# A change to a kernel

A Trainium2 kernel in raw Bass. Each change is traced through the code before it is run; then its result is given, and at the end why.

## The inputs

From the reference program:

~~~python
kernel_name = 'mk_conv_preact_d4_conv_nchw64_3fa3f0'
~~~

The reference program's inputs, by name, type and shape:

~~~text
x: float32 [32, 64, 112, 112]
L0_conv_weight: float32 [64, 64, 3, 3]
L0_conv_alpha: float32 [64, 1, 1]
L1_conv_weight: float32 [64, 64, 64, 64, 2]
L2_conv_weight: float32 [64, 64, 7, 7]
L2_conv_bias: float32 [64]
L3_conv_qkv_w: float32 [192, 64]
L3_conv_qkv_b: float32 [192]
L3_conv_proj_w: float32 [64, 64]
L3_conv_proj_b: float32 [64]
L3_conv_scale: float32 [1, 1, 64]
L3_conv_pos_enc: float32 [1, 64, 64]
L3_conv_dwc_w: float32 [8, 1, 5, 5]
L3_conv_dwc_b: float32 [8]
~~~

## The kernel

This version passes the check below. Parts that the changes do not touch are left out, as marked.

~~~python
from contextlib import ExitStack
import numpy as np
import concourse.bass as bass
from concourse import mybir
ALU = mybir.AluOpType
ACT = mybir.ActivationFunctionType
AX = mybir.AxisListType
F32 = mybir.dt.float32
F16 = mybir.dt.float16
BF16 = mybir.dt.bfloat16
P = 128
C = 64
# ... lines 13 to 73 left out
        for odd in range(2):
# ... lines 75 to 683 left out
                if ky >= 2:
                    pe.wait_ge(split, ky - 1)
                for t in range(TAPS):
                    ins = pe.transpose(ps[0:C, 3 * (ky % 2) + t // 8, C * (t % 8):C * (t % 8) + C],
                                       parts[:, :, ky, t], to["ident"][0:C, 0:C])
                ins.then_inc(turned, 1)
            pe.wait_ge(put, 1)
            pe.matmul(ps[0:C, 7, 0:1], to["wproj"][0:C], sbias[0:C], start=True, stop=True, skip_group_check=True)
            pe.matmul(ps[C:P, 7, 0:1], to["wproj"][0:C], sbias[0:C], start=True, stop=True, skip_group_check=True
                      ).then_inc(bias_sum, 1)
        @block.vector
        def _(dve):
            done = Count()
            dve.wait_ge(loaded, 16 * len(LOADS))
            by_head = lambda m: m.rearrange("p (h d) -> p d h", h=WS)
            by_place = lambda m: m.rearrange("p (d h) -> p d h", h=WS)
            dve.tensor_copy(by_place(pw_turned[:]), by_head(pw[:])).then_inc(reordered, 1)
            dve.tensor_reduce(top[:], conv_w[:].rearrange("p c t -> p (c t)"), AX.X, ALU.max,
                              apply_absolute_value=True).then_inc(dve_at, 1)
            dve.wait_ge(dve_at, done.next())
            dve.tensor_scalar(top[:], top[:], 1e-30, None, ALU.max).then_inc(dve_at, 1)
            dve.wait_ge(dve_at, done.next())
            dve.reciprocal(up[:], top[:]).then_inc(dve_at, 1)
            dve.wait_ge(dve_at, done.next())
            dve.tensor_scalar(to["unscale"][:], top[:], 1.0 / 256, None, ALU.mult)
            dve.tensor_scalar(conv_w[:], conv_w[:], up[:], 256.0, ALU.mult, ALU.mult).then_inc(dve_at, 1)
            dve.wait_ge(dve_at, done.next())
            h = conv_w[0:C].rearrange("o c (y x) -> o c y x", y=7)
            tap = {(kind, f): parts[:, :, :, FIRST_TAP[p]:FIRST_TAP[p] + n] for p, (kind, f, n) in enumerate(PRODUCTS)}
            for x, there in ((0, tap["a", 0][..., 0]), (4, tap["a", 0][..., 1]), (2, tap["c", 0][..., 0]),
                             (6, tap["c", 0][..., 1]), (1, tap["a", 2][..., 0]), (5, tap["a", 2][..., 1]),
                             (3, tap["c", 2][..., 0]), (5, tap["o", 2][..., 1]), (6, tap["c", 1][..., 1])):
                dve.tensor_copy(there, h[:, :, :, x])
            for x, y, there in ((0, 2, tap["o", 0][..., 0]), (4, 6, tap["o", 0][..., 1]), (1, 3, tap["o", 2][..., 0]),
                                (0, 1, tap["a", 1][..., 0]), (4, 5, tap["a", 1][..., 1]), (2, 3, tap["c", 1][..., 0])):
                ins = dve.tensor_tensor(there, h[:, :, :, x], h[:, :, :, y], ALU.add)
            ins.then_inc(dve_at, 1)
            dve.wait_ge(dve_at, done.next())
            for t in range(2):
                ins = dve.tensor_tensor(tap["o", 1][..., t], tap["a", 1][..., t], tap["c", 1][..., t], ALU.add)
            ins.then_inc(scaled_up, 1)
            dve.wait_ge(soft_done, 1)
            dve.scalar_tensor_tensor(soft[:], scale[:], 0.0, soft[:], ALU.max, ALU.add).then_inc(dve_at, 1)
            dve.wait_ge(dve_at, done.next())
            dve.reciprocal(inv_sc[:], soft[:]).then_inc(dve_at, 1)
            dve.wait_ge(dve_at, done.next())
            dve.tensor_tensor(qkvb[:, C:2 * C], qkvb[:, C:2 * C], pos[:], ALU.add).then_inc(dve_at, 1)
            dve.wait_ge(dve_at, done.next())
            for k in range(2):
                dve.tensor_tensor(to["bqk"][:, k], qkvb[:, C * k:C * k + C], inv_sc[:], ALU.mult)
            dve.tensor_copy(by_place(to["bv"][:]), by_head(qkvb[:, 2 * C:3 * C]))
            dve.tensor_scalar(to["epsc"][:], inv_sc[:], EPS, None, ALU.mult)
            dve.wait_ge(turned, 1)
            dve.wait_ge(cleared, 1)
            for r in range(2):
                rows = slice(C * r, C * r + C)
                for k in range(2):
                    dve.tensor_tensor(to["wqkv"][rows, k], ps[0:C, 7, C * k:C * k + C], inv_sc[0:C], ALU.mult)
                dve.tensor_copy(by_place(to["wqkv"][rows, 2]), by_head(ps[0:C, 7, P:P + C]))
                ins = dve.tensor_copy(to["wproj"][rows], ps[0:C, 7, P + C:2 * P])
            ins.then_inc(put, 1)
            for ky in range(7):
                dve.wait_ge(high_put, ky + 1)
                for q in range(2):
                    ins = dve.tensor_tensor(place(1, ky, q), turned_taps(ky), place(0, ky, q), ALU.subtract)
                ins.then_inc(split, 1)
            for t in range(25):
                for d in range(SPREAD_DVE):
                    if t == 0:
                        ins = dve.tensor_scalar(to["spread"][:, d], taps[:, t], stencil[:, d, t:t + 1], None, ALU.mult)
                    else:
                        ins = dve.scalar_tensor_tensor(to["spread"][:, d], taps[:, t], stencil[:, d, t:t + 1],
                                                       to["spread"][:, d], ALU.mult, ALU.add)
                ins.then_inc(dve_at, 1)
                dve.wait_ge(dve_at, done.next())
            dve.wait_ge(bias_sum, 1)
            dve.tensor_tensor(to["pbias"][:], ps[:, 7, 0:1], pb[:], ALU.add)
PIECES = (14, 26, 38, 52, 72, 112, 188, 204)
AHEAD = 112
FIRST_PIECES = (24, 40, 56, 72, 90, 138, 196, 204)
# ... lines 764 to 777 stand in the diff
        for odd in range(2):
            image(2 * t + (1 + odd), 1 - odd, True, True)
    start()
    image(0, 0, False, True)
    pairs(eng, images, step)
    image(images - 1, 1, True, False)
    last(images)
def large_conv_and_attention(nc, B, args, cst, x1, yf, out):
    with ExitStack() as keep:
        sb = lambda name, shape, dt=F32: keep.enter_context(nc.sbuf_tensor("c_" + name, shape, dt))
        ident = sb("ident", [P, P])
        group = sb("group", [P, P])
        head = sb("head", [P, HEADS])
        inv_h = sb("inv_h", [P, 2, H])
        inv_w = sb("inv_w", [P, W])
        wst = sb("wst", [P, 2, 4, TAPS, 2, C], F16)
        unscale = sb("unscale", [P, 1])
        cbias = sb("cbias", [P, 1])
        wqkv = sb("wqkv", [P, 3, C])
        wproj = sb("wproj", [P, C])
        bqk = sb("bqk", [P, 2, C])
        bv = sb("bv", [P, C])
        epsc = sb("epsc", [P, C])
        spread = sb("spread", [P, WS, P])
        pbias = sb("pbias", [P, 1])
        prepare_weights(nc, args, cst, dict(
            ident=ident, group=group, head=head, inv_h=inv_h, inv_w=inv_w, wst=wst, unscale=unscale,
            cbias=cbias, wqkv=wqkv, wproj=wproj, bqk=bqk, bv=bv, epsc=epsc, spread=spread, pbias=pbias))
        sem = lambda name: keep.enter_context(nc.semaphore("c_" + name))
        ps = keep.enter_context(nc.psum_tensor("c_ps", [P, 8, BANK], F32))
        xr = sb("xr", [P, 2, J, W])
        ys = sb("ys", [P, C, FP // 2])
        xp_all = sb("xp", [P, 2 * 9 * (RING + 3) * PW], F16)
        xp = xp_all[:].rearrange("p (s k j w) -> p s k j w", s=2, k=9, j=RING + 3)
        tn = sb("tn", [P, 2, SLOTS, ROWS, PW])
        z_low = sb("z_low", [P, Z_LOW, C])
        z_high = tn[:].rearrange("p b s j w -> p (b s j w)")[:, 0:(H - Z_LOW) * C].rearrange("p (h c) -> p h c", c=C)
        spare = ys[:].rearrange("p o w -> p (o w)")
        x1_last = spare[:, 0:8 * W].rearrange("p (j w) -> p j w", j=8)
        bs = sb("bs", [P, 3, NQ])
        sm = sb("sm", [P, 2, NQ])
        bn2 = sb("bn2", [P, CHUNKS, 6])
        bn3 = sb("bn3", [P, CHUNKS, 6])
        mv = sb("mv", [P, 2])
        st = sb("st", [P, 2])
        gst = sb("gst", [P, 4])
        nrm = sb("nrm", [P, 2, 2])
        xn = sb("xn", [P, 2 * Q7, TOK])
        qk = sb("qk", [P, 2, Q7, 2, C])
        v = sb("v", [P, WS + 1, 2 * Q7, WS])
        sq = sb("sq", [P, 2, Q7, 2, C])
        cube = sb("cube", [P, Q7, 2, 2, C])
        s2 = sb("s2", [P, 2 * Q7, 2])
        s6 = sb("s6", [P, 2 * Q7, 2])
        fac = sb("fac", [P, 2 * Q7, 2])
        qt = sb("qt", [P, QTOK])
        kvm = sb("kvm", [P, 2, Q7, HEADS])
        inv = sb("inv", [P, 2, Q7, WS])
        att = qt[:].rearrange("p (q r d h) -> p q r d h", q=Q7, r=2, d=WS)
        att_t = att.rearrange("p q r d h -> p (q r) (d h)")
        dw = sq[:].rearrange("p r q k c -> p (r q k c)")[:, 0:QTOK].rearrange("p (d w h) -> p d w h", d=WS, h=WS)
        o2 = kvm[:].rearrange("p w q x -> p (w q x)")[:, 0:8 * W].rearrange("p (j x) -> p j x", j=8)
        x1_in = [sem("x1_in0"), sem("x1_in1")]
        x1_five = [sem("x1_five0"), sem("x1_five1")]
        out_done = [sem("out_done0"), sem("out_done1")]
        names = """ys_in zeros c1_done c1_taken c2_done differed padded x2_done bn_at stats_done grouped var_done std_done
            rstd_done normed normed_low hi_done lo_done prod_done b_taken t_taken added x3_done xn_done qkv_done qk_taken
            u_done u2_done s2_done q3_done k3_done u6_done s6_done ratio_at ratio_done f_done scaled dwc_done qt_done qt_taken
            kv_done kvm_done num_done den_done inv_done ones x2_stats mul_done att_done turned_back back_taken
            proj_done o2_done xo_done dw_taken bn3_done x2_copied x2_put
            c1_turned x1_end x2_moved tn_cleared""".split()
        s = type("Semaphores", (), {n: sem(n) for n in names})
        block = keep.enter_context(nc.Block())
        spans = [(ROWS * k, min(ROWS * (k + 1), J + 3)) for k in range(NCH)]
        def ring(k, odd):
            lo, hi = spans[k]
            at = (lo + ODD_AT * odd) % RING
            places = [(at, hi - lo)]
            if lo and at == 0:
                places.append((RING, 3))
# ... lines 858 to 964 left out
        def _(pe):
# ... lines 966 to 1130 left out
            def row_fill(n, odd, a, more, i):
# ... lines 1132 to 1135 left out
                elif more and a == A7 - 1:
                    c1, c2, conv = ROW6_PE[i]
# ... lines 1138 to 1146 left out
            def image(n, odd, attention, more):
# ... lines 1148 to 1162 left out
                if more:
                    conv_some(n, odd, more, turn + TURN_PE[0])
# ... lines 1165 to 1167 left out
                if attention:
                    numerator(row)
                    conv_some(n, odd, more, turn + (TURN_PE[1] if more else CONV_MMS))
                    turn_back(row)
                    conv_some(n, odd, more, turn + (TURN_PE[2] if more else CONV_MMS))
# ... lines 1173 to 1396 left out
        def _(dve):
# ... lines 1398 to 1427 left out
            def add_x2(n, odd, lo, hi, first, last):
                for i in range(lo, hi):
                    c = C2_ORDER[i]
                    if c == 0:
                        dve.wait_ge(x1_in[odd], 8 * 5 * (n + (2 - odd)))
                    if c == 10:
                        dve.wait_ge(x1_five[odd], 8 * (n + (2 - odd)))
                    if c == 12:
                        dve.wait_ge(s.x1_end, 16 * (n + 1))
                    if c not in COPIED:
                        dve.wait_ge(s.c2_done, n * CHUNKS + (i + 1))
                        dve.tensor_tensor(x2_rows(odd, c), ps[:, x2_bank(i), 0:N4], x2_rows(odd, c), ALU.add
                                          ).then_inc(s.x2_done, 1)
                for i in range(first, last):
                    x2_stats(n, odd, i)
# ... lines 1443 to 1593 left out
            def start():
                turn_c1(0, C1_DVE)
                add_x2(0, 0, 0, CHUNKS, 0, CHUNKS)
# ... lines 1597 to 1605 left out
            def turn(n, odd, attention):
                row, after = n * A7 - 1, 1 - odd
                for part in TURN_X2:
                    add_x2(n + 1, after, *part)
                dve.wait_ge(s.x2_stats, (n + 2) * CHUNKS)
                norm(0, 2 * n + 1, bn2)
                padded_low(n + 1, after, 0)
                padded_low(n + 1, after, 1)
                if attention:
                    divide(row)
                    multiply(row)
                    add_depthwise(row)
                take_t(n, odd, A7 - 1, 3)
                differ(n + 1, 0)
                differ(n + 1, 1)
                take_t(n, odd, A7 - 1, 4)
                take_t(n, odd, A7 - 1, 5)
                low_part(n + 1, after, 0)
                padded_low(n + 1, after, 2)
                low_part(n + 1, after, 1)
                for p in range(6, NP):
                    take_t(n, odd, A7 - 1, p)
                differ(n + 1, 2)
                padded_low(n + 1, after, 3)
                low_part(n + 1, after, 2)
                x3_stats(n, odd, A7 - 1)
                x3_norm(n, 2 * n + 2)
                differ(n + 1, 3)
            def image(n, odd, attention, more):
                def early(a, at):
                    if more and a == A7 - 1:
                        turn_c1(n + 1, ROW6_TURNED[at:at + 1])
                        if at == 2:
                            add_x2(n + 1, 1 - odd, *ROW6_X2[0])
                        return
                    if a == 0 and above_zero(n):
                        if at == 0:
                            low_part(n, odd, 3)
                            padded_low(n, odd, 4)
                        if at == 1:
                            differ(n, 4)
                        if at == 2:
                            low_part(n, odd, 4)
                    if at == (2 if a == 0 else 0):
                        take_t(n, odd, a, 3)
                def middle(a):
                    if more and a == A7 - 1:
                        add_x2(n + 1, 1 - odd, *ROW6_X2[1])
                        return
                    take_t(n, odd, a, 4)
                    take_t(n, odd, a, 5)
                    if more and a == A7 - 2:
                        for p in range(6, NP):
                            take_t(n, odd, a, p)
                def late(a, at):
                    if more and a == A7 - 1:
                        add_x2(n + 1, 1 - odd, *ROW6_X2[2 + at])
                    elif more and a == A7 - 2:
                        if at == 1:
                            turn_c1(n + 1, ROW5_TURNED)
                    elif at == 0:
                        take_t(n, odd, a, 6)
                        take_t(n, odd, a, 7)
                        take_t(n, odd, a, 8)
                def pad(a, what, k):
                    if what == "differ":
                        differ(n, EARLY + 2 * a + k)
                    else:
                        low_part(n, odd, EARLY + 2 * a + k)
                if attention:
                    for a in range(A7):
                        attend((n - 1) * A7 + a, a, lambda at: early(a, at), lambda: middle(a), lambda at: late(a, at),
                               lambda what, k: pad(a, what, k), lambda: x3_stats(n, odd, a - 1) if a else None)
                else:
                    for c in range(A7 - 1):
                        for p in range(NB, NP):
                            take_t(n, odd, c, p)
                        for k in range(EARLY + 2 * c, EARLY + 2 * c + 2):
                            differ(n, k)
                            low_part(n, odd, k)
                        if c:
                            x3_stats(n, odd, c - 1)
                    x3_stats(n, odd, A7 - 2)
                    turn_c1(n + 1, C1_DVE)
                    add_x2(n + 1, 1 - odd, 0, 12, 0, 12)
                if more:
                    turn(n, odd, attention)
                else:
                    row = n * A7 - 1
                    divide(row)
                    multiply(row)
                    add_depthwise(row)
                    x3_stats(n, odd, A7 - 1)
                    x3_norm(n, 2 * n + 1)
            def last(n):
                row = (n - 1) * A7
                for a in range(A7):
                    attend(row + a, a, lambda at: None, lambda: None, lambda at: None, lambda what, k: None, lambda: None)
                divide(row + A7 - 1)
                multiply(row + A7 - 1)
                add_depthwise(row + A7 - 1)
            image_steps(dve, B, start, image, last)
        @block.gpsimd
        def _(pool):
            pool.memset(tn[:], 0.0)
            pool.memset(ys[:], 0.0).then_inc(s.zeros, 1)
            pool.memset(v[:, WS], 1.0).then_inc(s.ones, 1)
            def put_x2(n, odd, i):
                if i == 0:
                    pool.wait_ge(x1_in[odd], 8 * 5 * (n + (2 - odd)))
                    pool.nop(nofuse=True)
                pool.wait_ge(s.x2_copied, n * len(COPIED) + (i + 1))
                pool.nop(nofuse=True)
                here = x2_rows(odd, COPIED[i])
                pool.tensor_tensor(here, x2_copy(i), here, ALU.add).then_inc(s.x2_put, 1)
            def clear_borders(n):
                pool.wait_ge(s.c2_done, CHUNKS * (n + 1))
                pool.nop(nofuse=True)
                pool.memset(tn[:].rearrange("p b s j w -> p (b s j) w")[:, :, 0:PW:PW - 1], 0.0).then_inc(s.tn_cleared, 1)
                pool.wait_ge(s.tn_cleared, n + 1)
                pool.nop(nofuse=True)
            def differ(n, k):
                if k >= NCH:
                    return
                lo, hi = spans[k]
                at = lambda slot: tn[:, k % 2, slot, 0:hi - lo]
                pool.wait_ge(s.normed, n * NCH + (k + 1))
                pool.nop(nofuse=True)
                if k < EARLY:
                    pool.wait_ge(s.normed_low, n * EARLY + (k + 1))
                    pool.nop(nofuse=True)
                pool.tensor_tensor(tn[:, k % 2, E_AT:E_AT + 3:2, 0:hi - lo, 1:1 + QW],
                                   tn[:, k % 2, X0_AT:SLOTS:X2_AT - X0_AT, 0:hi - lo, 1:1 + QW],
                                   at(E_AT + 1)[:, :, 1:1 + QW].unsqueeze(1).to_broadcast([P, 2, hi - lo, QW]), ALU.subtract)
                pool.tensor_tensor(at(PLANE["o"])[:, :, 1:PW], at(X2_AT)[:, :, 0:PW - 1], at(PLANE["o"] + 1)[:, :, 1:PW],
                                   ALU.subtract)
                pool.tensor_tensor(at(PLANE["o"] + 2)[:, :, 1:1 + QW], at(X0_AT)[:, :, 1:1 + QW],
                                   at(PLANE["o"] + 1)[:, :, 1:1 + QW], ALU.subtract).then_inc(s.differed, 1)
            def add_conv(n, odd, c, half):
                chunk = n * A7 + c
                here = phases(xr, odd, c)[:, 2 * half:2 * half + 2]
                apart = lambda t: t.rearrange("p (j i) -> p j i", j=CROWS)
                pool.wait_ge(s.t_taken, NT * chunk + HALVES * (half + 1))
                pool.nop(nofuse=True)
                pool.tensor_tensor(here, apart(sm[:, half]).unsqueeze(1).to_broadcast([P, 2, CROWS, QW]), here, ALU.add
                                   ).then_inc(s.added, 1)
                pool.wait_ge(s.added, 2 * chunk + (half + 1))
                pool.nop(nofuse=True)
                ins = pool.tensor_tensor(here, bs[:, 0:2].rearrange("p f (j i) -> p f j i", j=CROWS), here, ALU.add)
                if half:
                    ins.then_inc(s.x3_done, 1)
            def add_out(l, a, odd):
                pool.wait_ge(s.o2_done, l + 1)
                pool.nop(nofuse=True)
                here = xr[:, odd, 8 * a:8 * a + 8]
                pool.tensor_tensor(here, o2, here, ALU.add).then_inc(s.xo_done, 1)
            def attend(l, a, odd, before, between, after):
                before()
                pool.wait_ge(s.u2_done, l + 1)
                pool.nop(nofuse=True)
                if above_zero(l):
                    pool.wait_ge(s.qt_done, l)
                    pool.nop(nofuse=True)
                    pool.wait_ge(s.kv_done, 2 * l)
                    pool.nop(nofuse=True)
                for k, done in ((0, s.q3_done), (1, s.k3_done)):
                    pool.tensor_tensor(cube[:, :, k].rearrange("p q r c -> p r q c"), sq[:, :, :, k], qk[:, :, :, k], ALU.mult
                                       ).then_inc(done, 1)
# ... lines 1774 to 1859 left out
~~~

## The check

Each version is built for the chip and then run in the instruction-level simulator with its race detector on. The run must end, and the outputs must be finite and agree with the reference within bounds. A version can fail by a data race, a semaphore race, a deadlock, NaN or inf, wrong values, a read of memory that it has not written, or a refusal by the build. The simulator fills memory that was never written with NaN and refuses most reads of bytes that still belong to an earlier tile.

## Change 1, to the kernel above

~~~diff
--- before.py
+++ after.py
@@ -764,14 +764,14 @@
 STAT_BANK = 2
 FIRST_STATS_AT = 70
 ROW5_PE = ((14, 0), (26, 0), (38, 0), (56, 0), (92, 0), (92, 2), (92, 10), (92, 12))
-ROW6_PE = ((14, 0, 0), (15, 0, 0), (16, 0, 0), (16, 2, 0), (16, 4, 0), (16, 8, 0), (16, 12, 72), (16, 12, 92))
-TURN_PE = (140, 192, 204)
+ROW6_PE = ((14, 0, 0), (15, 0, 0), (16, 0, 0), (16, 2, 0), (16, 4, 0), (16, 8, 0), (16, 10, 60), (16, 12, 60))
+TURN_PE = (92, 170, 196)
 C1_DVE = (2, 5, 8, 11, 14)
 ROW5_C1, ROW6_C1 = (0, 1, 3, 4, 6, 7, 9, 10), (12, 13, 15)
 ROW5_TURNED, ROW6_TURNED = (2, 5, 8), (11, 14)
 ROW6_COPIES = ((0,), (1, 2), ())
-ROW6_X2 = ((0, 3, 0, 0), (3, 7, 0, 2), (7, 10, 2, 8), (10, 12, 8, 12))
-TURN_X2 = ((12, 14, 12, 14),)
+ROW6_X2 = ((0, 3, 0, 0), (3, 7, 0, 2), (7, 10, 2, 8), (10, 10, 8, 10))
+TURN_X2 = ((10, 12, 10, 10), (12, 14, 10, 14))
 C2_ORDER = (0, 1, 2, 3, 4, 5, 6, 7, 8, 9, 12, 13, 10, 11)
 def image_steps(eng, images, start, image, last):
     def step(t):
~~~

### Trace

1. The hunk, line by line.
 - `ROW6_PE`: the last two triples go from `(16, 12, 72), (16, 12, 92)` to `(16, 10, 60), (16, 12, 60)`. PE reaches c2 step 12 one slot later and issues fewer conv matmuls in row 6.
 - `TURN_PE`: (140, 192, 204) becomes (92, 170, 196), the limits passed to `conv_some` in the turn.
 - `ROW6_X2`: the last part goes from `(10, 12, 8, 12)` to `(10, 10, 8, 10)`.
 - `TURN_X2`: one part `(12, 14, 12, 14)` becomes `(10, 12, 10, 10), (12, 14, 10, 14)`.
 - Touched: `x2_bank(i)` in PSUM, `x2_rows` in `xr`, `bn2`, and semaphores `c2_done`, `x2_done`, `x2_stats`.

2. Does an attention image with `more` still handle each chunk once? Row 6 adds 0–3, 3–7, 7–10 and nothing for 10–10; its stats run none, 0–2, 2–8, 8–10. The turn adds 10–12 and 12–14, with stats none and then 10–14. That makes 14 adds (less those in `COPIED`) and 14 stats, each once and in order. On this path the regrouping is balanced.

3. Could DVE wait there for a c2 that PE has put off? `add_x2` waits `c2_done >= n * CHUNKS + (i + 1)`. For i = 10 and 11 PE issues c2 to 12 at the last `ROW6_PE` triple, while DVE now asks later, in the turn. PE's own bank waits are in left-out lines (966–1130), so their exact values cannot be checked. The printed order gives no cycle.

4. `TURN_PE`: the arguments still ascend, 60 then 92, 170 and 196. With `more` false, the second and third calls use `CONV_MMS`, but the first, `turn + TURN_PE[0]`, is under `if more`. Where conv matmuls 196 to 204 finish is in left-out lines, so this stays open and is not charged.

5. Who else runs `turn`? `image_steps` calls `image(0, 0, False, True)` after `start()`. On DVE the `else` branch ends with `add_x2(n + 1, 1 - odd, 0, 12, 0, 12)`, whose literal 12 is outside the diff. Then `if more: turn(n, odd, attention)` runs every part of `TURN_X2`. Formerly 0–12 met 12–14. Now 0–12 is followed by (10, 12, 10, 10): indices 10 and 11 are handled again. `C2_ORDER[10]` and `[11]` are chunks 12 and 13.

6. What the repeat does to the adds: for each of 12 and 13 not in `COPIED`, `c2_done` is already high enough, so `ps[:, x2_bank(i), 0:N4]` is added to `x2_rows` a second time and `x2_done` rises again. `COPIED` is in a left-out line, so whether both chunks take this branch is unknown. PE may already have been given the bank through the first `x2_done`; `x2_bank` is also left out, so a PSUM overlap is possible but not established.

7. The stats do not depend on `COPIED`. `for i in range(first, last): x2_stats(n, odd, i)` has no such test. Counting `x2_stats` with CHUNKS = 14: `start()` gives 14, the first image's early call gives 12, total 26. The turn's second part calls it for 10, 11, 12, 13, raising the total to 27, 28, 29, 30. The old constants gave 14 + 12 + 2 = 28, which matches one increment per call.

8. The next line is `dve.wait_ge(s.x2_stats, (n + 2) * CHUNKS)`, with n = 0 a wait for 28. The repeated stat of index 11 satisfies it. Nothing printed then waits for totals 29 and 30, the statistics of indices 12 and 13, before `norm(0, 2 * n + 1, bn2)` takes `bn2`. The Trainium skill's VectorE page says the drain does not make a same-engine read-after-write safe without a semaphore. The `norm` body is left out, but the count it relies on is spent two increments early.

9. The surplus persists. At the next turn the target (n + 2) * 14 is again met two statistics early, so each later norm of `bn2` has the same unordered read. Where chunk 12 or 13 is not copied, the repeated add is also followed by a repeated stat, while `x2_done` was already past the old count for that index; the body that waits is left out.

10. Weighing: all waits are `>=` and the surplus only opens them early, so a hang is not what this produces. Doubled x2 rows would give finite wrong values by the end. The unordered read of `bn2` comes earlier and holds on every schedule, because it follows from the counts, and the race detector is on. All these increments come from DVE, so a semaphore race is less apt. The forecast is a data race in the first image's turn, with wrong values as second choice.

Verdict before the run: it fails with a data race (chance of passing: 3 in 100).

### Result

The version failed with a data race.

~~~text
PsumBankConflict: PSUM bank conflict (core 0): DVE READ(c_ps) and the earlier PE WRITE(c_ps) both use PSUM bank 0, partitions 0-31, and nothing orders them: the earlier instruction is PE instruction #14698 and engine DVE is only synchronized with PE instructions through #14694.
Prior Instruction I-10098 :  PE Matmult out=[dt.float32@c_ps_set+336:[[4096, 128], [1, 112]]] in=[dt.float32@c_inv_w_set:[[112, 128], [1, 112]], dt.float32@c_tn_set+1664:[[3360, 128], [1, 128]]] start_tensor_calc=False stop_tensor_calc=True tile_size=(128, 128) tile_position=(0, 0)  update:S[c_c2_done]++1
Current Instruction I-26928 : DVE TensorTensor wait:S[c_c2_done]>=25 out=[dt.float32@c_ys_set:[[4096, 128], [1, 448]]] in=[dt.float32@c_ps_set:[[4096, 128], [1, 448]], dt.float32@c_ys_set:[[4096, 128], [1, 448]]] op=AluOpType.add  update:S[c_x2_done]++1
~~~

## Trying a fix

Step 5 found it. `c2_done` >= 25 is n = 1, i = 10, repeated by `(10, 12, 10, 10)`. The earlier PE WRITE #14698, four past #14694, is likely c2 index 12, reusing bank 0 after the first add. The first image's early call must stop at 10.

~~~diff
--- before.py
+++ after.py
@@ -1688,5 +1688,5 @@
                     x3_stats(n, odd, A7 - 2)
                     turn_c1(n + 1, C1_DVE)
-                    add_x2(n + 1, 1 - odd, 0, 12, 0, 12)
+                    add_x2(n + 1, 1 - odd, 0, 10, 0, 10)
                 if more:
                     turn(n, odd, attention)
~~~

The early call now covers 0 to 9, and the turn adds and takes statistics of 10 to 13 once each. The total is again 14 + 10 + 4 = 28, so the wait before `norm` is exact. The turn follows at once on DVE, so later adds should not block PE. The remaining risk is the shorter `TURN_PE` and `ROW6_PE` limits, whose uses are partly left out and may hide a second fault. Chance of passing: 80 in 100.

The patched version passed the check.

The run confirms that stopping the early call at 10 clears the reported conflict; the patched version was not run on a chip. The patch cures the fault: each index is handled once, and all four tables of the change stay. In the first image the statistics of 10 and 11 now follow the adds of 12 and 13. That index 12 was the PE write is a guess at the left-out `x2_bank`. PE's side of the first image is in left-out lines, so that it fits the new split rests on the passing run alone.

## Why change 1 failed

The Trainium skill's PSUM page has the chip raise an error and return wrong data on a collision. Even without overlap, the repeat adds the bank to the rows of chunk 12 a second time, so a chip would give wrong values too (not run). Before the change, the early call's 12 met `(12, 14, 12, 14)`, so each wait stood before that index's single read.

The trace in hindsight. The root cause, step 5's double handling, is right, but the pair finally blamed is not the reported one. Step 6 had the reported kind of conflict and left it as "possible but not established"; the result settles it, and shows that chunk 12 takes the add branch, so it is not in `COPIED`. Step 1 is false in placing `x2_rows` in `xr` alone: the message shows the rows of chunk 12 in `c_ys`, where `x1_last` lies.

Step 10 is false in "The unordered read of `bn2` comes earlier": the reported pair is the repeated add of index 10, which DVE issues before the norm. Its "holds on every schedule" rested on the left-out `norm` and `x2_stats` bodies; no run shows that pair.

The counts 26, 28 and 30 recount correctly if each `x2_stats` call increments once. In the patched version that surplus is gone too.

To carry over. When a split point moves in a table of ranges, check every caller that reaches the same tail, a special first-image branch with a literal bound included. A chunk handled twice passes its `>=` wait on an old count and can read a PSUM bank already being refilled.
